# A change to a kernel

A Trainium2 kernel in raw Bass. Each change is traced through the code before it is run; then its result is given, and at the end why.

## The inputs

From the reference program:

~~~python
kernel_name = 'mk_hybrid_d2_jaxref_r8_12bae8'
~~~

The reference program's inputs, by name, type and shape:

~~~text
L0_attn_a_x: float32 [2, 512, 512]
L0_attn_a_w_q: float32 [512, 512]
L0_attn_a_w_k: float32 [512, 512]
L0_attn_a_w_v: float32 [512, 512]
L0_attn_a_w_o: float32 [512, 512]
L0_attn_b_W_in: float32 [2048, 512]
L0_attn_b_conv_w: float32 [1024, 4]
L0_attn_b_conv_b: float32 [1024]
L0_attn_b_W_x: float32 [64, 1024]
L0_attn_b_W_dt: float32 [1024, 32]
L0_attn_b_b_dt: float32 [1024]
L0_attn_b_A_log: float32 [1024, 16]
L0_attn_b_D: float32 [1024]
L0_attn_b_W_out: float32 [512, 1024]
L0_ffn_w_gate: float32 [1376, 512]
L0_ffn_b_gate: float32 [1376]
L0_ffn_w_up: float32 [1376, 512]
L0_ffn_b_up: float32 [1376]
L0_ffn_w_down: float32 [512, 1376]
L0_ffn_b_down: float32 [512]
L1_attn_a_wq: float32 [4096, 512]
L1_attn_a_wk: float32 [1024, 512]
L1_attn_a_wv: float32 [1024, 512]
L1_attn_a_wo: float32 [512, 4096]
L1_attn_b_w_gate: float32 [1376, 512]
L1_attn_b_w_up: float32 [1376, 512]
L1_attn_b_w_down: float32 [512, 1376]
L1_ffn_route_w: float32 [8, 512]
L1_ffn_A: float32 [8, 16, 512]
L1_ffn_Bw: float32 [8, 512, 16]
~~~

## The kernel

This version passes the check below. Parts that the changes do not touch are left out, as marked.

~~~python
from contextlib import ExitStack
import numpy as np
import concourse.bass as bass
from concourse import mybir
F32 = mybir.dt.float32
F32R = mybir.dt.float32r
I32 = mybir.dt.int32
BF16 = mybir.dt.bfloat16
ALU = mybir.AluOpType
ACT = mybir.ActivationFunctionType
AX = mybir.AxisListType
P = 128
B, L, H = 2, 512, 512
TT, HC = L // P, H // P
INTER = 1376
FK = -(-INTER // P)
D_IN, N_ST, R_DT, K_CONV = 1024, 16, 32, 4
DT = D_IN // P
A_HEADS, A_DK = 32, 16
G_KV, G_REP, G_HD = 8, 4, 128
GH = G_KV * G_REP
SYS, IMG = 35, 107
E, R_LORA = 8, 16
EW = E * R_LORA + E
ARENA = 19300
TOPK = INTER // 2
TK_W = [512, 512, INTER - 1024]
LN_EPS, RMS_EPS = 1e-5, 1e-6
RING, RING_IN = 8, 4
HL = L // 2
QS = 8
def unit_names():
    names = [("aq", m) for m in range(HC)] + [("ak", m) for m in range(HC)]
    names += [("av", c) for c in range(HC)] + [("ao", c) for c in range(HC)]
    names += [(w, k) for k in range(FK) for w in ("fg", "fu", "fd")]
    names += [(w, i) for i in range(DT) for w in ("mx", "mg", "mo")]
    names += [("gv", i) for i in range(2 * HC)] + [("gk", g) for g in range(G_KV)]
    names += [(w, h) for h in range(G_KV * G_REP) for w in ("gq", "go")]
    names += [(w, j, c) for j in range(len(TK_W)) for w in ("tg", "tu") for c in range(HC)]
    names += [("td", k) for k in range(FK)]
    return names
UNIT_AT = {n: i for i, n in enumerate(unit_names())}
def schedule():
    s = []
    def ffn(b):
        return [("ffn", b, k) for k in range(FK + 1)]
    def scan(b):
        return [("scan", b, half, i, q) for half in range(2) for i in range(DT) for q in range(N_ST // QS)]
    def back(b):
        return [("mback", b, i) for i in range(DT + 1)]
    def mix(a, c):
        out, done = [], 0
        for n, item in enumerate(a):
            out.append(item)
            want = (n + 1) * len(c) // len(a)
            out += c[done:want]
            done = want
        return out
# ... lines 59 to 69 left out
def item_units(item):
# ... lines 71 to 83 left out
    if kind == "gqa":
        out = [("gv", i) for i in range(2 * HC)] + [("gk", 0), ("gq", 0)]
        for h in range(G_KV * G_REP):
            if h + 1 < G_KV * G_REP:
                if (h + 1) % G_REP == 0:
                    out.append(("gk", (h + 1) // G_REP))
                out.append(("gq", h + 1))
            if h % G_REP == 0 and h:
                out += [("go", h - G_REP + r) for r in range(G_REP)]
        return out + [("go", G_KV * G_REP - G_REP + r) for r in range(G_REP)]
# ... lines 94 to 96 left out
def columns(widths):
    at, out = 0, {}
    for name, w in widths:
        out[name] = (at, at + w)
        at += w
    return out, at
CONST, CONST_W = columns([("ident", P), ("mask", P), ("key_scale", P), ("cos", L), ("sin", L), ("rev", E)])
SMALL, SMALL_W = columns([("b_gate", FK), ("b_up", FK), ("conv_w", DT * K_CONV), ("conv_b", DT), ("b_dt", DT), ("D", DT),
                          ("A_log", DT * N_ST), ("W_x", DT * 64), ("W_dt", D_IN), ("route_A", HC * (E * R_LORA + E)), ("Bw", H)])
SEMS = """const_in small_in bdown_in x_in x_out unit_in_0 unit_in_1 unit_in_2 unit_in_3
unit_hi unit_split unit_used consts_ready eps_set negA_exp dve_step act_step x_added
ln_stat ln_sqrt ln_rows ln_turned ln_hi ln_lo
a_proj a_hi a_lo a_stack_out_0 a_stack_out_1 a_stack_in_0 a_stack_in_1 a_v a_v_kept a_scores a_shift a_exp
a_turned a_pT_act a_pT_dve a_values a_normed o_turned o_hi o_lo a_out
f_gate f_up f_gated f_mul f_split f_acc
m_proj m_pad_zero m_pad m_conv m_silu m_ssm m_ssm_kept m_rms_in m_rms_sqrt m_rows m_turned m_rows_kept m_bc_out m_bc_in
# ... lines 113 to 118 left out
def added_by_row(items):
    per = dict(attn_out=TT, gqa=TT * G_KV, lora=TT, topk=TT)
    total, done = 0, {}
    for it in items:
        n = per.get(it[0], 0)
        if it[0] == "ffn" and it[2] == FK or it[0] == "mback" and it[2] == DT:
            n = TT
        total += n
        done[it[1]] = total if n else done.get(it[1], 0)
    return done
def hybrid_layers(nc, x_d, units_d, const_d, small_d, bdown_d, out_d):
# ... lines 130 to 137 left out
    with ExitStack() as ctx:
        def sb(name, shape, dt=F32):
            return ctx.enter_context(nc.sbuf_tensor(name, shape, dt))
        s = {n: ctx.enter_context(nc.semaphore(n)) for n in SEMS}
# ... lines 142 to 153 left out
        x = sb("x_sb", [P, B, TT, H])
        hT_hi = sb("hT_hi", [P, B, HC, L], F32R)
        hT_lo = sb("hT_lo", [P, B, HC, L], F32R)
        w_in = sb("w_in", [P, RING_IN, 512])
        w_hi = sb("w_hi", [P, RING, 512], F32R)
        w_lo = sb("w_lo", [P, RING, 512], F32R)
        stat = sb("stat", [P, TT, 6])
        mv = sb("mv", [P, TT, 2])
        sd = sb("sd", [P, TT])
        f_g = sb("f_g", [P, 512])
        f_s = sb("f_s", [P, 512])
        f_hi = sb("f_hi", [P, 2, 512], F32R)
        f_lo = sb("f_lo", [P, 2, 512], F32R)
        areas = {"rows": (nc.sbuf_base, TT * H)}
        areas["stages"] = (nc.sbuf_base + 4 * TT * H, ARENA)
        cuts = {}
        def cut(stage, words, parts=1, dt=F32):
            at = cuts.get(stage, 0)
            cuts[stage] = at + words
            base, size = areas["rows" if stage in ("n", "l") else "stages"]
            assert cuts[stage] <= size, (stage, cuts[stage])
            t = nc.alloc_sbuf_tensor_at(f"{stage}_{at}", [P, words * 4 // mybir.dt.size(dt)], dt, offset=base + 4 * at, align_bytes=4)
            return t[:, :] if parts == 1 else t[:, :].rearrange("p (a c) -> p a c", a=parts)
        xn = cut("n", TT * H, TT)
        a_hi, a_lo = cut("a", 1024, 2, F32R), cut("a", 1024, 2, F32R)
        a_v = cut("a", TT * H, TT)
        a_q, a_k = cut("a", 1024, 2, F32R), cut("a", 1024, 2, F32R)
        a_p, a_pT = cut("a", 1024, 2), cut("a", 1024, 2)
        a_o = cut("a", TT * H, TT)
        a_oT_hi, a_oT_lo = cut("a", HC * L, HC, F32R), cut("a", HC * L, HC, F32R)
        a_max, a_shift = cut("a", 8), cut("a", 8)
        a_sum, a_inv = cut("a", 16), cut("a", 8)
        m_xs = cut("m", DT * L, DT)
        cuts["m_front"] = cuts["m"]
        m_bc = cut("m", 2 * N_ST * HL, 2 * N_ST)
        m_e, m_l, m_v = cut("m", HL), cut("m", HL), cut("m", HL)
        m_dt, m_dtx = cut("m", 2 * HL, 2), cut("m", 2 * HL, 2)
        m_dA, m_u, m_hc = cut("m", 4 * HL, 4), cut("m", 4 * HL, 4), cut("m", 4 * HL, 4)
        m_h = cut("m", 4 * HL, 4)
        m_last = cut("m", DT * N_ST)
        m_pad = cut("m_front", 2 * 516, 2)
        m_acc = cut("m_front", 1024, 2)
        m_ssmT = cut("m", 512)
        m_ssm, m_sq = cut("m_front", TT * 64, TT), cut("m_front", TT * 64, TT)
        m_rms = cut("m_front", 3 * TT)
        g_v = cut("g", TT * 1024, TT)
        g_sw, g_t1, g_t2, g_qk = cut("g", 512), cut("g", 512), cut("g", 512), cut("g", 512)
        g_k0_hi, g_k0_lo = cut("g", P, 1, F32R), cut("g", P, 1, F32R)
        g_k_hi, g_k_lo = cut("g", 512, 1, F32R), cut("g", 512, 1, F32R)
        g_q_hi, g_q_lo = cut("g", 1024, 2, F32R), cut("g", 1024, 2, F32R)
        g_s0 = cut("g", P)
        g_pr = cut("g", 1024, 2)
        g_pT = cut("g", TT * L, TT)
        g_a_hi, g_a_lo = cut("g", G_REP * L, G_REP, F32R), cut("g", G_REP * L, G_REP, F32R)
        g_max, g_sh, g_sum, g_inv = cut("g", TT), cut("g", TT), cut("g", TT), cut("g", TT)
# ... lines 209 to 219 left out
        ps = ctx.enter_context(nc.psum_tensor("ps", [P, 8, 512], F32))
        def col(name, lo=0, hi=None):
            a, b = (CONST if name in CONST else SMALL)[name]
            t = const if name in CONST else small
            return t[:, a + lo:(a + hi if hi is not None else b)]
        def across(ap, n):
            return ap.unsqueeze(ap.ndim).broadcast_to(list(ap.shape) + [n])
        ident = col("ident")
        stack_d = nc.dram_tensor("stack_scratch", (B, 2, A_HEADS, 4, A_DK, L), F32, kind="Internal").ap()
        bc_d = nc.dram_tensor("bc_scratch", (B, 2 * N_ST, L), F32, kind="Internal").ap()
        def counting(eng, step=None):
            made, seen, uses = {}, {}, {}
            def did(ins, sem=None):
                sem = step if sem is None else sem
                ins.then_inc(sem, 1)
                made[sem.name] = made.get(sem.name, 0) + 1
                eng.wait_ge(sem, made[sem.name])
            def need(sem, k=1):
                seen[sem.name] = seen.get(sem.name, 0) + k
                eng.wait_ge(sem, seen[sem.name])
            def reuse(name, sem, depth=1, step=1):
                uses[name] = uses.get(name, 0) + 1
                if uses[name] > depth:
                    eng.wait_ge(sem, step * (uses[name] - depth))
            def f_reuse():
                uses["f"] = uses.get("f", 0) + 1
                if uses["f"] > 2:
                    eng.wait_ge(s["unit_used"], down_units[uses["f"] - 3] + 1)
            def skip_f():
                uses["f"] = uses.get("f", 0) + 1
            return dict(did=did, need=need, reuse=reuse, f_reuse=f_reuse, skip_f=skip_f)
        block = ctx.enter_context(nc.Block())
        @block.sync
        def _(sp):
# ... lines 254 to 260 left out
            def load_units(upto):
                while at["u"] < min(upto, len(order)):
                    u = at["u"]
                    if u >= RING_IN:
                        sp.wait_ge(s["unit_split"], u - RING_IN + 1)
                    sp.dma_start(w_in[:, u % RING_IN], units_d[UNIT_AT[order[u]]]).then_inc(unit_in[u % RING_IN], 16)
                    at["u"] += 1
            def load_bc(b, half):
                for r in range(0, 2 * N_ST, 4):
                    sp.dma_start(m_bc[:, r:r + 4], bc_d[b, r:r + 4, half * HL:(half + 1) * HL].partition_broadcast(P))\
                        .then_inc(s["m_bc_in"], 16)
            for n, it in enumerate(items):
                nxt = first_unit[n] + len(item_units(it))
                b = it[1]
                if it[0] == "attn_qkv":
                    load_units(first_unit[n] + 2 * HC)
                    for qk in range(2):
                        for m in range(HC):
                            for part, sem, src in ((0, s["a_hi"], a_hi), (1, s["a_lo"], a_lo)):
                                c["need"](sem)
                                for r in range(2):
                                    slot = 2 * part + r if qk == 0 else 2 * r + part
                                    for h in range(8):
                                        sp.dma_start(stack_d[b, qk, 8 * m + h, slot], src[h * A_DK:(h + 1) * A_DK, m % 2].bitcast(F32))\
                                            .then_inc(stack_out[m % 2], 16)
                    load_units(nxt)
# ... lines 287 to 312 left out
        def _(pool):
            c = counting(pool)
            at = {"u": 0}
            def split_units(upto):
                while at["u"] < min(upto, len(order)):
                    u = at["u"]
                    raw, r = w_in[:, u % RING_IN], u % RING
                    pool.wait_ge(unit_in[u % RING_IN], 16 * (u // RING_IN + 1))
                    if u >= RING:
                        pool.wait_ge(s["unit_used"], u - RING + 1)
                    c["did"](nc.gpsimd.tensor_scalar(w_hi[:, r], raw, 1.0, 1.0, ALU.mult, ALU.mult), s["unit_hi"])
                    c["did"](nc.gpsimd.tensor_tensor(w_lo[:, r], raw, w_hi[:, r].bitcast(F32), ALU.subtract), s["unit_split"])
                    at["u"] += 1
            for n, it in enumerate(items):
                if it[0] == "scan":
# ... lines 328 to 333 left out
                    for st in range(q * QS, (q + 1) * QS, 2):
                        c["reuse"]("m_u", s["m_h"], 2, 2)
                        slot = st // 2 % 2 * 2
                        c["did"](nc.gpsimd.tensor_tensor(m_u[:, slot:slot + 2], m_dtx[:, i % 2].unsqueeze(1).broadcast_to([P, 2, HL]),
# ... lines 338 to 341 left out
        def _(pe):
            c = counting(pe)
            need = c["need"]
            T = nc.tensor
            drains, drained = {}, {}
            at = {"u": 0, "owed": 0, "stacks": [0, 0]}
            def claim(bank, sem):
                if bank in drained:
                    pe.wait_ge(*drained[bank])
                drains[sem.name] = drains.get(sem.name, 0) + 1
                drained[bank] = (sem, drains[sem.name])
                return ps[:, bank]
            def mm(out, lhsT, rhs, start, stop, sem=None):
                ins = T.matmul(out, lhsT, rhs, start=start, stop=stop)
                if sem is not None:
                    ins.then_inc(sem, 1)
                elif at["owed"]:
                    ins.then_inc(s["unit_used"], at["owed"])
                    at["owed"] = 0
            def mm3(out, lhi, llo, rhi, rlo, start, stop, sem=None):
                mm(out, llo, rhi, start, False)
                mm(out, lhi, rlo, False, False)
                mm(out, lhi, rhi, False, stop, sem)
            def turn(out, in_, sem=None):
                ins = T.transpose(out, in_, ident)
                if sem is not None:
                    ins.then_inc(sem, 1)
            def unit(name, ahead=0):
                u = at["u"] + ahead
                assert order[u] == name, (order[u], name)
                pe.wait_ge(s["unit_split"], u + 1)
                return w_hi[:, u % RING], w_lo[:, u % RING]
            def release(k=1):
                at["u"] += k
                at["owed"] += k
            def project(bank_ap, name, b, sem):
                hi, lo = unit(name)
                for k in range(HC):
                    w = slice(k * P, (k + 1) * P)
                    mm3(bank_ap, hi[:, w], lo[:, w], hT_hi[:, b, k], hT_lo[:, b, k], k == 0, k == HC - 1,
                        sem if k == HC - 1 else None)
                release()
            def rows(bank_ap, names, src_hi, src_lo, t, width, sem):
                for k in range(HC):
                    hi, lo = unit(names[k], k)
                    w = slice(t * P, (t + 1) * P)
                    mm3(bank_ap[:, 0:width], src_hi[:, k, w], src_lo[:, k, w], hi[:, 0:width], lo[:, 0:width],
                        k == 0, k == HC - 1, sem if k == HC - 1 else None)
            def turn_tiles(src, turned, drain):
                for k in range(HC):
                    o = claim(k, drain)
                    for t in range(TT):
                        turn(o[:, t * P:(t + 1) * P], src[:, t, k * P:(k + 1) * P], turned if t == TT - 1 else None)
            def ln(b):
                need(s["ln_rows"], TT)
                turn_tiles(xn, s["ln_turned"], s["ln_lo"])
                need(s["ln_lo"], HC)
            def attn_qkv(b):
                for w in ("aq", "ak"):
                    for m in range(HC):
                        project(claim(4 + m % 2, s["a_lo"]), (w, m), b, s["a_proj"])
                for t in range(TT):
                    rows(claim(t, s["a_v_kept"]), [("av", k) for k in range(HC)], hT_hi[:, b], hT_lo[:, b], t, H, s["a_v"])
                release(HC)
                need(s["a_v_kept"], TT)
            def attn_heads(b):
                steps = A_HEADS * TT
                for n in range(steps + 3):
                    if n < steps:
                        j, h, t = n // 8, n // 4 % 2, n % 4
                        if n % 8 == 0:
                            at["stacks"][j % 2] += 32
                            pe.wait_ge(stack_in[j % 2], at["stacks"][j % 2])
                        k = slice(64 * h, 64 * h + 64)
                        mm(claim(n % 3, s["a_exp"]), a_q[k, j % 2, t * P:(t + 1) * P], a_k[k, j % 2, :], True, True, s["a_scores"])
                    if 2 <= n < steps + 2:
                        m = n - 2
                        need(s["a_exp"])
                        o = claim(3 + m % 2, s["a_pT_act"] if m % 2 else s["a_pT_dve"])
                        for kt in range(TT):
                            turn(o[:, kt * P:(kt + 1) * P], a_p[:, m % 2, kt * P:(kt + 1) * P], s["a_turned"] if kt == TT - 1 else None)
                    if n >= 3:
                        m = n - 3
                        j, h, t = m // 8, m // 4 % 2, m % 4
                        need(s["a_pT_act"] if m % 2 else s["a_pT_dve"])
                        if m % 8 == 0:
                            claim(6 + j % 2, s["a_normed"])
                        at_o, at_v = (t * 2 + h) * A_DK, (2 * j + h) * A_DK
                        for kt in range(TT):
                            mm(ps[:, 6 + j % 2, at_o:at_o + A_DK], a_pT[:, m % 2, kt * P:(kt + 1) * P],
                               a_v[:, kt, at_v:at_v + A_DK], kt == 0, kt == TT - 1, s["a_values"] if kt == TT - 1 else None)
            def attn_out(b):
                need(s["a_normed"], A_HEADS // 2)
                turn_tiles(a_o, s["o_turned"], s["o_lo"])
                need(s["o_lo"], HC)
                for t in range(TT):
                    rows(claim(4 + t % 2, s["x_added"]), [("ao", k) for k in range(HC)], a_oT_hi, a_oT_lo, t, H, s["a_out"])
                release(HC)
            def down(name, k, last, split, acc, kp=P):
                need(split)
                hi, lo = unit(name)
                for t in range(TT):
                    if k == 0:
                        claim(t, s["x_added"])
                    w = slice(t * P, (t + 1) * P)
                    mm3(ps[:, t], f_hi[0:kp, k % 2, w], f_lo[0:kp, k % 2, w], hi[0:kp], lo[0:kp], k == 0, k == last,
                        acc if k == last else None)
                release()
            def ffn(b, k):
                if k < FK:
                    project(claim(4, s["f_gated"]), ("fg", k), b, s["f_gate"])
                    project(claim(5, s["f_mul"]), ("fu", k), b, s["f_up"])
                if k:
                    down(("fd", k - 1), k - 1, FK - 1, s["f_split"], s["f_acc"])
            def mfront(b):
                for i in range(DT):
                    project(claim(4 + i % 2, s["m_pad"]), ("mx", i), b, s["m_proj"])
                need(s["m_silu"], DT)
                claim(6, s["m_ssm_kept"])
                for t in range(TT):
                    for i in range(DT):
                        mm(ps[:, 6, t * 64:(t + 1) * 64], m_xs[:, i, t * P:(t + 1) * P], col("W_x", i * 64, (i + 1) * 64),
                           i == 0, i == DT - 1, s["m_ssm"] if (t, i) == (TT - 1, DT - 1) else None)
                need(s["m_rows"])
                o = claim(7, s["m_rows_kept"])
                for t in range(TT):
                    turn(o[0:64, t * P:(t + 1) * P], m_ssm[:, t], s["m_turned"] if t == TT - 1 else None)
                need(s["m_rows_kept"])
            def scan(b, half, i, q):
                def time_step(i):
                    mm(claim(6, s["m_dt_clip"])[:, 0:HL], col("W_dt", i * P, (i + 1) * P)[0:R_DT],
                       m_ssmT[0:R_DT, half * HL:(half + 1) * HL], True, True, s["m_dt_pre"])
                if (i, q) == (0, 0):
                    time_step(0)
                if q == 0:
                    claim(7, s["m_y_kept"])
                for st in range(q * QS, (q + 1) * QS, 2):
                    need(s["m_hc"])
                    slot = st // 2 % 2 * 2
                    mm(ps[:, 7], ident, m_hc[:, slot:slot + 2].rearrange("p a t -> p (a t)"), st == 0, st == N_ST - 2, s["m_y"])
                if q == 0 and i + 1 < DT:
                    time_step(i + 1)
            def mback(b, i):
                if i < DT:
                    project(claim(4 + i % 2, s["f_gated"]), ("mg", i), b, s["f_gate"])
                    drains[s["f_mul"].name] += 1
                if i:
                    down(("mo", i - 1), i - 1, DT - 1, s["f_split"], s["f_acc"])
            def gqa(b):
# ... lines 491 to 497 left out
                def scores(h, t):
                    w = (t + 1) * P
                    o = claim(1 + t % 3, s["g_exp"])
                    q_hi, q_lo = g_q_hi[:, h % 2, t * P:w], g_q_lo[:, h % 2, t * P:w]
                    if t == 0:
                        mm3(o[:, 0:P], q_hi, q_lo, g_k0_hi, g_k0_lo, True, True, s["g_scores"])
                    else:
                        mm3(o[:, 0:w], q_hi, q_lo, g_k_hi[:, 0:w], g_k_lo[:, 0:w], True, False)
                        mm(o[:, t * P:w], ident_r[:, :], mask_r[:, :], False, True, s["g_scores"])
                def turns(h, t):
                    need(s["g_p"])
                    o = claim(4 + t % 2, s["g_pT_act"] if t % 2 else s["g_pT_dve"])
                    for kt in range(t + 1):
                        turn(o[:, kt * P:(kt + 1) * P], g_pr[:, t % 2, kt * P:(kt + 1) * P], s["g_turned"] if kt == t else None)
                def values(h):
                    need(s["g_pT_act"], 2)
                    need(s["g_pT_dve"], 2)
                    o = claim(6, s["g_lo"])
                    for kt in range(TT):
                        mm(o[:, kt * P:], g_v[:, kt, h // G_REP * P:(h // G_REP + 1) * P], g_pT[:, kt, kt * P:],
                           kt == 0, kt == TT - 1, s["g_values"] if kt == TT - 1 else None)
                def out_rows(g):
                    need(s["g_lo"], G_REP)
                    for t in range(TT):
                        o = claim(7 if t % 2 else 0, s["x_added"])
                        for r in range(G_REP):
                            hi, lo = unit(("go", g * G_REP + r), r)
                            w = slice(t * P, (t + 1) * P)
                            mm3(o, g_a_hi[:, r, w], g_a_lo[:, r, w], hi, lo, r == 0, r == G_REP - 1,
                                s["g_out"] if r == G_REP - 1 else None)
                    release(G_REP)
                for h in range(GH):
# ... lines 530 to 544 left out
                    turns(h, 2)
                    if h % G_REP == 0 and h:
                        out_rows(h // G_REP - 1)
                    turns(h, 3)
                values(GH - 1)
                out_rows(G_KV - 1)
            def lora(b):
                for t in range(TT):
                    o = claim(4 + t // 2, s["l_read"]) if t % 2 == 0 else ps[:, 4 + t // 2]
                    a, w = t % 2 * EW, slice(t * P, (t + 1) * P)
                    for k in range(HC):
                        mm3(o[:, a:a + EW], hT_hi[:, b, k, w], hT_lo[:, b, k, w], ra_hi[:, k * EW:(k + 1) * EW],
                            ra_lo[:, k * EW:(k + 1) * EW], k == 0, k == HC - 1, s["l_h"] if k == HC - 1 and t % 2 else None)
                need(s["l_wh"])
                o = claim(6, s["l_kept"])
                for t in range(TT):
                    turn(o[:, t * P:(t + 1) * P], l_wh[:, t], s["l_turned"] if t == TT - 1 else None)
                need(s["l_kept"])
                for t in range(TT):
                    mm(claim(t, s["x_added"]), l_whT[:, t * P:(t + 1) * P], col("Bw"), True, True, s["l_out"])
            def topk(b):
                for j, w in enumerate(TK_W):
# ... lines 567 to 571 left out
                for k in range(FK + 1):
                    if k < FK:
                        kp = min(P, INTER - k * P)
                        o = claim(4 + k % 2, s["k_lo"])
                        for t in range(TT):
                            turn(o[0:kp, t * P:(t + 1) * P], k_s[:, t, k * P:k * P + kp], s["k_turned"] if t == TT - 1 else None)
                    if k:
                        down(("td", k - 1), k - 1, FK - 1, s["k_lo"], s["k_acc"], min(P, INTER - (k - 1) * P))
            stages = dict(ln=ln, attn_qkv=attn_qkv, attn_heads=attn_heads, attn_out=attn_out, ffn=ffn, mfront=mfront,
                          scan=scan, mback=mback, gqa=gqa, lora=lora, topk=topk)
            pe.wait_ge(s["const_in"], 16)
            pe.wait_ge(s["small_in"], 16)
            pe.wait_ge(s["consts_ready"], 1)
            for it in items:
                stages[it[0]](*it[1:])
        @block.scalar
        def _(act):
            c = counting(act, s["act_step"])
            did, need, reuse = c["did"], c["need"], c["reuse"]
            A = nc.scalar.activation
            heads_done = {"a": 0, "g": 0}
            def ln(b):
                need(s["ln_stat"])
                did(A(sd[:, :], mv[:, :, 1], ACT.Sqrt, bias=eps[:, 0:1]), s["ln_sqrt"])
                for k in range(HC):
                    need(s["ln_turned"])
                    did(A(hT_hi[:, b, k], ps[:, k], ACT.Copy), s["ln_hi"])
            def attn_qkv(b):
                for m in range(2 * HC):
                    need(s["a_proj"])
                    reuse(f"a_hi{m % 2}", stack_out[m % 2], 1, 32 * 16)
                    did(A(a_hi[:, m % 2], ps[:, 4 + m % 2], ACT.Copy), s["a_hi"])
                for t in range(TT):
                    need(s["a_v"])
                    did(A(a_v[:, t], ps[:, t], ACT.Copy), s["a_v_kept"])
            def attn_heads(b):
                base = heads_done["a"]
                for n in range(A_HEADS * TT + 2):
                    if n < A_HEADS * TT:
                        need(s["a_shift"])
                        reuse("a_p", s["a_turned"], 2)
                        if n % 8 == 0:
                            reuse("a_sum", s["a_normed"], 2)
                        did(A(a_p[:, n % 2], ps[:, n % 3], ACT.Exp, bias=a_shift[:, n % 4:n % 4 + 1], scale=A_DK ** -0.5,
                              accum_out=a_sum[:, n % 16:n % 16 + 1]), s["a_exp"])
                    m = n - 2
                    if m >= 0 and m % 2:
                        act.wait_ge(s["a_turned"], base + m + 1)
                        if base + m >= 2:
                            act.wait_ge(s["a_values"], base + m - 1)
                        did(A(a_pT[:, 1], ps[:, 4], ACT.Copy), s["a_pT_act"])
                heads_done["a"] += A_HEADS * TT
            def attn_out(b):
                for k in range(HC):
                    need(s["o_turned"])
                    did(A(a_oT_hi[:, k], ps[:, k], ACT.Copy), s["o_hi"])
            def ffn(b, k):
                if k < FK:
                    need(s["f_gate"])
                    reuse("f_g", s["f_mul"])
                    did(A(f_g[:, :], ps[:, 4], ACT.Silu, bias=col("b_gate", k, k + 1)), s["f_gated"])
            def mfront(b):
                need(s["m_pad_zero"])
                for i in range(DT + 1):
                    if i < DT:
                        need(s["m_proj"])
                        reuse("m_pad", s["m_conv"], 2)
                        did(A(m_pad[:, i % 2, K_CONV - 1:K_CONV - 1 + L], ps[:, 4 + i % 2], ACT.Copy), s["m_pad"])
                    if i:
                        need(s["m_conv"])
                        did(A(m_xs[:, i - 1], m_acc[:, (i - 1) % 2], ACT.Silu), s["m_silu"])
                need(s["m_rms_in"])
                did(A(m_rms, m_rms, ACT.Sqrt, bias=eps[:, 1:2]), s["m_rms_sqrt"])
                need(s["m_turned"])
                did(A(m_ssmT[0:64, :], ps[0:64, 7], ACT.Copy), s["m_rows_kept"])
            def scan(b, half, i, q):
                def time_step(i):
                    need(s["m_dt_pre"])
                    reuse("m_e", s["m_dt_sub"])
                    bias = col("b_dt", i, i + 1)
                    did(A(m_e, ps[:, 6, 0:HL], ACT.Abs, bias=bias))
                    did(A(m_e, m_e, ACT.Exp, scale=-1.0), s["m_dt_exp"])
                    did(A(m_l, m_e, ACT.Ln, bias=1.0), s["m_dt_ln"])
                if (i, q) == (0, 0):
                    time_step(0)
                if q == 0:
                    need(s["m_dtx"])
                for st in range(q * QS, (q + 1) * QS):
                    reuse("m_dA", s["m_h"], 4)
                    did(A(m_dA[:, st % 4], m_dt[:, i % 2], ACT.Exp, scale=negA[:, i * N_ST + st:i * N_ST + st + 1]), s["m_dA"])
                if q == 0 and i + 1 < DT:
                    time_step(i + 1)
            def mback(b, i):
                if i < DT:
                    need(s["f_gate"])
                    reuse("f_g", s["f_mul"])
                    did(A(f_g[:, :], ps[:, 4 + i % 2], ACT.Silu), s["f_gated"])
            def gqa(b):
                for half in range(2):
                    for t in range(TT):
                        need(s["g_v"])
                        did(A(g_v[:, t, half * 512:(half + 1) * 512], ps[:, t], ACT.Copy), s["g_v_kept"])
                def swap(bank, sem):
                    need(sem)
                    reuse("g_sw", s["g_rot"])
                    did(A(g_sw[0:64, :], ps[64:128, bank], ACT.Copy), s["g_swap"])
                    did(A(g_sw[64:128, :], ps[0:64, bank], ACT.Copy), s["g_swap"])
                def exp(t):
                    w = (t + 1) * P
                    need(s["g_shift"])
                    reuse("g_pr", s["g_turned"], 2)
                    did(A(g_pr[:, t % 2, 0:w], g_s0 if t == 0 else ps[:, 1 + t % 3, 0:w], ACT.Exp, bias=g_sh[:, t:t + 1],
                          scale=G_HD ** -0.5, accum_out=g_sum[:, t:t + 1]), s["g_exp"])
                def keep_turned(t):
                    act.wait_ge(s["g_turned"], heads_done["g"] * TT + t + 1)
                    if heads_done["g"]:
                        act.wait_ge(s["g_values"], heads_done["g"])
                    did(A(g_pT[:, 0:t + 1, t * P:(t + 1) * P], ps[:, 4 + t % 2, 0:(t + 1) * P].rearrange("p (a c) -> p a c", c=P),
                          ACT.Copy), s["g_pT_act"])
                def keep_values(h):
                    need(s["g_values"])
                    if h % G_REP == 0:
                        reuse("g_a_hi", s["g_out"], 1, TT)
                    did(A(g_a_hi[:, h % G_REP], ps[:, 6], ACT.Copy), s["g_hi"])
                swap(0, s["g_k"])
                swap(7, s["g_q"])
# ... lines 698 to 712 left out
            def lora(b):
                need(s["l_turned"])
                did(A(l_whT, ps[:, 6], ACT.Copy), s["l_kept"])
            def topk(b):
                lo = 0
# ... lines 718 to 723 left out
                for k in range(FK):
                    kp = min(P, INTER - k * P)
                    need(s["k_turned"])
                    c["f_reuse"]()
                    did(A(f_hi[0:kp, k % 2], ps[0:kp, 4 + k % 2], ACT.Copy), s["k_hi"])
            stages = dict(ln=ln, attn_qkv=attn_qkv, attn_heads=attn_heads, attn_out=attn_out, ffn=ffn, mfront=mfront,
                          scan=scan, mback=mback, gqa=gqa, lora=lora, topk=topk)
            act.wait_ge(s["small_in"], 16)
            act.wait_ge(s["eps_set"], 2)
            did(A(negA[:, :], col("A_log"), ACT.Exp), s["negA_exp"])
            act.wait_ge(s["consts_ready"], 1)
            for it in items:
                if it[0] in ("ffn", "mback"):
# ... lines 737 to 740 left out
        def _(dve):
            c = counting(dve, s["dve_step"])
            did, need, reuse = c["did"], c["need"], c["reuse"]
            V = nc.vector
            done = {"a": 0, "g": 0, "bits": 0}
            def split(hi, lo, src, sem):
                did(V.tensor_copy(hi, src))
                did(V.tensor_tensor(lo, src, hi.bitcast(F32), ALU.subtract), sem)
            def add_rows(b, t, bank):
                did(V.tensor_tensor(x[:, b, t], x[:, b, t], ps[:, bank], ALU.add), s["x_added"])
            def ln(b):
                for t in range(TT):
                    did(V.bn_stats(stat[:, t], x[:, b, t]))
                    did(V.bn_aggr(mv[:, t], stat[:, t]), s["ln_stat"] if t == TT - 1 else None)
                need(s["ln_sqrt"])
                did(V.reciprocal(sd[:, :], sd[:, :]))
                for t in range(TT):
                    did(V.tensor_scalar(xn[:, t], x[:, b, t], mv[:, t, 0:1], sd[:, t:t + 1], ALU.subtract, ALU.mult), s["ln_rows"])
                for k in range(HC):
                    need(s["ln_hi"])
                    did(V.tensor_tensor(hT_lo[:, b, k], ps[:, k], hT_hi[:, b, k].bitcast(F32), ALU.subtract), s["ln_lo"])
            def attn_qkv(b):
                for m in range(2 * HC):
                    need(s["a_hi"])
                    reuse(f"a_lo{m % 2}", stack_out[m % 2], 1, 32 * 16)
                    did(V.tensor_tensor(a_lo[:, m % 2], ps[:, 4 + m % 2], a_hi[:, m % 2].bitcast(F32), ALU.subtract), s["a_lo"])
            def attn_heads(b):
                base = done["a"]
                steps = A_HEADS * TT
                for n in range(steps + 4):
                    if n < steps:
                        r = slice(n % 4, n % 4 + 1)
                        need(s["a_scores"])
                        if n >= 4:
                            dve.wait_ge(s["a_exp"], base + n - 3)
                        did(V.reduce_max(a_max[:, r], ps[:, n % 3], AX.X))
                        did(V.tensor_scalar(a_shift[:, r], a_max[:, r], -A_DK ** -0.5, None, ALU.mult), s["a_shift"])
                    m = n - 2
                    if 0 <= m < steps and m % 2 == 0:
                        dve.wait_ge(s["a_turned"], base + m + 1)
                        if base + m >= 2:
                            dve.wait_ge(s["a_values"], base + m - 1)
                        did(V.tensor_copy(a_pT[:, 0], ps[:, 3]), s["a_pT_dve"])
                    m = n - 4
                    if m >= 0 and m % 8 == 7:
                        j = m // 8
                        dve.wait_ge(s["a_values"], base + m + 1)
                        did(V.reciprocal(a_inv, a_sum[:, j % 2 * 8:j % 2 * 8 + 8]))
                        inv = across(a_inv.rearrange("p (h t) -> p t h", h=2), A_DK)
                        did(V.tensor_tensor(a_o[:, :, 32 * j:32 * j + 32].rearrange("p t (h d) -> p t h d", h=2),
                                            ps[:, 6 + j % 2, 0:128].rearrange("p (t h d) -> p t h d", t=TT, h=2), inv, ALU.mult),
                            s["a_normed"])
                done["a"] += steps
            def attn_out(b):
                for k in range(HC):
                    need(s["o_hi"])
                    did(V.tensor_tensor(a_oT_lo[:, k], ps[:, k], a_oT_hi[:, k].bitcast(F32), ALU.subtract), s["o_lo"])
                for t in range(TT):
                    need(s["a_out"])
                    add_rows(b, t, 4 + t % 2)
            def add_accumulators(b, acc):
                for t in range(TT):
                    need(acc)
                    add_rows(b, t, t)
            def ffn(b, k):
                if k == 0:
                    for t in range(TT):
                        did(V.tensor_tensor(x[:, b, t], x[:, b, t], bdown[:, :], ALU.add))
                if k < FK:
                    need(s["f_gated"])
                    need(s["f_up"])
                    did(V.scalar_tensor_tensor(f_s[:, :], ps[:, 5], col("b_up", k, k + 1), f_g[:, :], ALU.add, ALU.mult), s["f_mul"])
                    c["f_reuse"]()
                    split(f_hi[:, k % 2], f_lo[:, k % 2], f_s[:, :], s["f_split"])
                else:
                    add_accumulators(b, s["f_acc"])
            def mfront(b):
                did(V.memset(m_pad[:, :, 0:K_CONV - 1], 0.0), s["m_pad_zero"])
                for i in range(DT):
                    need(s["m_pad"])
                    if i >= 2:
                        dve.wait_ge(s["m_silu"], b * DT + i - 1)
                    acc = m_acc[:, i % 2]
                    w = [col("conv_w", i * K_CONV + j, i * K_CONV + j + 1) for j in range(K_CONV)]
# ... lines 825 to 832 left out
                for k, (lo, hi) in enumerate(parts):
                    ms = m_rms[:, k * TT:(k + 1) * TT]
                    did(V.reduce_sum(ms, m_sq[:, :, lo:hi], AX.X))
                    did(V.tensor_scalar(ms, ms, 1.0 / (hi - lo), None, ALU.mult), s["m_rms_in"] if k == 2 else None)
                need(s["m_rms_sqrt"])
# ... lines 838 to 841 left out
            def scan(b, half, i, q):
                tokens = slice(half * HL, (half + 1) * HL)
                def time_step(i):
                    need(s["m_dt_exp"])
                    dt = m_dt[:, i % 2]
                    did(V.tensor_scalar(m_v, m_e, 1.0, 1.0, ALU.add, ALU.subtract))
                    did(V.tensor_scalar(dt, ps[:, 6, 0:HL], col("b_dt", i, i + 1), 0.0, ALU.add, ALU.max), s["m_dt_clip"])
                    did(V.tensor_tensor(m_v, m_v, m_e, ALU.subtract))
                    need(s["m_dt_ln"])
                    did(V.tensor_tensor(m_v, m_l, m_v, ALU.subtract), s["m_dt_sub"])
                    did(V.tensor_tensor(dt, dt, m_v, ALU.add))
                    did(V.tensor_tensor(m_dtx[:, i % 2], dt, m_xs[:, i, tokens], ALU.mult), s["m_dtx"])
                if (i, q) == (0, 0):
                    time_step(0)
                for st in range(q * QS, (q + 1) * QS, 2):
                    slot = st // 2 % 2 * 2
                    need(s["m_u"])
                    for r in range(2):
                        need(s["m_dA"])
                        at = i * N_ST + st + r
                        did(V.tensor_tensor_scan(m_h[:, slot + r], m_dA[:, slot + r], m_u[:, slot + r],
                                                 m_last[:, at:at + 1] if half else 0.0, ALU.mult, ALU.add), s["m_h"])
                    reuse("m_hc", s["m_y"], 2)
                    did(V.tensor_tensor(m_hc[:, slot:slot + 2], m_h[:, slot:slot + 2], m_bc[:, N_ST + st:N_ST + st + 2], ALU.mult), s["m_hc"])
                    if half == 0:
                        at = i * N_ST + st
                        did(V.tensor_copy(m_last[:, at:at + 2].unsqueeze(2), m_h[:, slot:slot + 2, HL - 1:HL]))
                if q == 0 and i + 1 < DT:
                    time_step(i + 1)
                need(s["m_y"], QS // 2)
# ... lines 872 to 875 left out
            def mback(b, i):
                if i < DT:
                    need(s["f_gated"])
                    did(V.tensor_tensor(f_s[:, :], m_xs[:, i], f_g[:, :], ALU.mult), s["f_mul"])
                    c["f_reuse"]()
                    split(f_hi[:, i % 2], f_lo[:, i % 2], f_s[:, :], s["f_split"])
                else:
                    add_accumulators(b, s["f_acc"])
            def gqa(b):
                def rope(bank):
                    need(s["g_swap"], 2)
                    did(V.tensor_tensor(g_t1, ps[:, bank], col("cos"), ALU.mult), s["g_cos"])
                    did(V.tensor_tensor(g_t2, g_sw, col("sin"), ALU.mult), s["g_rot"])
                    did(V.tensor_tensor(g_qk, g_t1, g_t2, ALU.add))
                def rope_k():
                    rope(0)
                    if done["g"]:
                        dve.wait_ge(s["g_scores"], done["g"] * TT)
                    split(g_k0_hi, g_k0_lo, g_qk[:, 0:P], None)
                    did(V.tensor_scalar(g_qk[:, 0:SYS], g_qk[:, 0:SYS], 0.5, None, ALU.mult))
                    did(V.tensor_scalar(g_qk[:, SYS:IMG], g_qk[:, SYS:IMG], 1.5, None, ALU.mult))
                    split(g_k_hi, g_k_lo, g_qk, s["g_k_split"])
                def rope_q(h):
                    rope(7)
                    split(g_q_hi[:, h % 2], g_q_lo[:, h % 2], g_qk, s["g_q_split"])
                def shift(t):
                    need(s["g_scores"])
                    src = ps[:, 1 + t % 3, 0:(t + 1) * P]
                    if t == 0:
                        did(V.tensor_tensor(g_s0, src, col("key_scale"), ALU.mult))
                        did(V.tensor_tensor(g_s0, g_s0, col("mask"), ALU.add))
                        src = g_s0
                    did(V.reduce_max(g_max[:, t:t + 1], src, AX.X))
                    did(V.tensor_scalar(g_sh[:, t:t + 1], g_max[:, t:t + 1], -G_HD ** -0.5, None, ALU.mult), s["g_shift"])
                def norm(t):
                    need(s["g_exp"])
                    p = g_pr[:, t % 2, 0:(t + 1) * P]
                    did(V.reciprocal(g_inv[:, t:t + 1], g_sum[:, t:t + 1]))
                    did(V.tensor_scalar(p, p, g_inv[:, t:t + 1], None, ALU.mult), s["g_p"])
                def keep_turned(t):
                    dve.wait_ge(s["g_turned"], done["g"] * TT + t + 1)
                    if done["g"]:
                        dve.wait_ge(s["g_values"], done["g"])
                    did(V.tensor_copy(g_pT[:, 0:t + 1, t * P:(t + 1) * P],
                                      ps[:, 4 + t % 2, 0:(t + 1) * P].rearrange("p (a c) -> p a c", c=P)), s["g_pT_dve"])
                def values_low(h):
                    need(s["g_hi"])
                    did(V.tensor_tensor(g_a_lo[:, h % G_REP], ps[:, 6], g_a_hi[:, h % G_REP].bitcast(F32), ALU.subtract), s["g_lo"])
                def add_group():
                    for t in range(TT):
                        need(s["g_out"])
                        add_rows(b, t, 7 if t % 2 else 0)
# ... lines 928 to 970 left out
            def topk(b):
# ... lines 972 to 982 left out
                with dve.Fori(0, 31) as bit:
                    def step(ins, k):
                        ins.then_inc(s["k_bits"], 1)
                        dve.wait_ge(s["k_bits"], bit * per + (base + k + 1))
                    step(V.tensor_scalar(k_cand, k_t, k_bit, None, ALU.bitwise_or), 0)
                    for t in range(TT):
# ... lines 989 to 1014 left out
            did(V.memset(eps[:, 1:2], RMS_EPS), s["eps_set"])
            dve.wait_ge(s["const_in"], 16)
            dve.wait_ge(s["small_in"], 16)
            dve.wait_ge(s["bdown_in"], 16)
            dve.wait_ge(s["x_in"], 32)
            did(V.tensor_copy(ident_r[:, :], ident))
            did(V.tensor_copy(mask_r[:, :], col("mask")))
            split(ra_hi[:, :], ra_lo[:, :], col("route_A"), None)
            dve.wait_ge(s["negA_exp"], 1)
            did(V.tensor_scalar(negA[:, :], negA[:, :], -1.0, None, ALU.mult), s["consts_ready"])
            for it in items:
                stages[it[0]](*it[1:])
def unit_block(name, w):
    def out_tile(m, rows):
        part = np.zeros((P, H), np.float32)
        part[:rows.shape[0]] = rows
        return part.T.reshape(HC, P, P).transpose(1, 0, 2).reshape(P, HC * P)
    def in_rows(cols):
        part = np.zeros((P, 512), np.float32)
        part[:cols.shape[1], :cols.shape[0]] = cols.T
        return part
# ... lines 1036 to 1055 left out
    def put(name, v):
        c[:, slice(*CONST[name])] = v
# ... lines 1058 to 1061 left out
    inv = np.float32(1.0) / np.float32(10000.0) ** (np.arange(0, G_HD, 2, dtype=np.float32) / np.float32(G_HD))
# ... lines 1063 to 1070 left out
    def put(name, v):
        a, b = SMALL[name]
        c[:v.shape[0], a:b] = v.reshape(v.shape[0], -1)
    def by_tile(v, n):
        pad = np.zeros((n * P,) + v.shape[1:], np.float32)
        pad[:v.shape[0]] = v
        return pad.reshape((n, P) + v.shape[1:]).swapaxes(0, 1)
# ... lines 1078 to 1090 left out
def kernel(**inputs):
# ... lines 1092 to 1102 left out
    args = [nc.dram_tensor(n, a.shape, mybir.dt.from_np(a.dtype), kind="ExternalInput").ap() for n, a in arrays.items()]
    out = nc.dram_tensor("out", (B, L, H), F32, kind="ExternalOutput").ap()
# ... lines 1105 to 1108 left out
~~~

## The check

Each version is built for the chip and then run in the instruction-level simulator with its race detector on. The run must end, and the outputs must be finite and agree with the reference within bounds. A version can fail by a data race, a semaphore race, a deadlock, NaN or inf, wrong values, a read of memory that it has not written, or a refusal by the build. The simulator fills memory that was never written with NaN and refuses most reads of bytes that still belong to an earlier tile. The race detector takes semaphore waits and drains, with what follows from them, as order. Queue order serves between TensorE's matmuls and transposes, except in the row-tile case below; on another engine it does not order a compute instruction's write after an earlier compute instruction's read, whatever the distance. It also counts as data races, when nothing orders them, two engines on one PSUM bank and 32-partition quadrant, reads included; two matmuls from different row tiles of one tiling mode into one bank and quadrant; and two Pool instructions in which different Q7 cores both read or both write the same 16 partitions, the cores being counted from each operand's start partition. A wait on an engine's compute instruction covers its earlier compute instructions. Most reads of SBUF or PSUM bytes last written under another tensor's name are refused, padding included.

## Change 1, to the kernel above

~~~diff
--- before.py
+++ after.py
@@ -22,6 +22,7 @@
 SYS, IMG = 35, 107
 E, R_LORA = 8, 16
 EW = E * R_LORA + E
+A_TURN, A_VALUES = 3, 5
 ARENA = 19300
 TOPK = INTER // 2
 TK_W = [512, 512, INTER - 1024]
@@ -178,7 +179,7 @@
         a_hi, a_lo = cut("a", 1024, 2, F32R), cut("a", 1024, 2, F32R)
         a_v = cut("a", TT * H, TT)
         a_q, a_k = cut("a", 1024, 2, F32R), cut("a", 1024, 2, F32R)
-        a_p, a_pT = cut("a", 1024, 2), cut("a", 1024, 2)
+        a_p, a_pT = cut("a", 2048, 4), cut("a", 3 * 512, 3)
         a_o = cut("a", TT * H, TT)
         a_oT_hi, a_oT_lo = cut("a", HC * L, HC, F32R), cut("a", HC * L, HC, F32R)
         a_max, a_shift = cut("a", 8), cut("a", 8)
@@ -406,30 +407,34 @@
                 need(s["a_v_kept"], TT)
             def attn_heads(b):
                 steps = A_HEADS * TT
-                for n in range(steps + 3):
+                for n in range(steps + A_VALUES):
                     if n < steps:
                         j, h, t = n // 8, n // 4 % 2, n % 4
                         if n % 8 == 0:
                             at["stacks"][j % 2] += 32
                             pe.wait_ge(stack_in[j % 2], at["stacks"][j % 2])
                         k = slice(64 * h, 64 * h + 64)
-                        mm(claim(n % 3, s["a_exp"]), a_q[k, j % 2, t * P:(t + 1) * P], a_k[k, j % 2, :], True, True, s["a_scores"])
-                    if 2 <= n < steps + 2:
-                        m = n - 2
+                        mm(claim(n % 4, s["a_exp"]), a_q[k, j % 2, t * P:(t + 1) * P], a_k[k, j % 2, :], True, True, s["a_scores"])
+                    m = n - A_TURN
+                    if 0 <= m < steps:
                         need(s["a_exp"])
-                        o = claim(3 + m % 2, s["a_pT_act"] if m % 2 else s["a_pT_dve"])
+                        o = claim(4 + m % 3, s["a_pT_act"] if m % 2 else s["a_pT_dve"])
                         for kt in range(TT):
-                            turn(o[:, kt * P:(kt + 1) * P], a_p[:, m % 2, kt * P:(kt + 1) * P], s["a_turned"] if kt == TT - 1 else None)
-                    if n >= 3:
-                        m = n - 3
+                            turn(o[:, kt * P:(kt + 1) * P], a_p[:, m % 4, kt * P:(kt + 1) * P], s["a_turned"] if kt == TT - 1 else None)
+                    m = n - A_VALUES
+                    if m >= 0:
                         j, h, t = m // 8, m // 4 % 2, m % 4
                         need(s["a_pT_act"] if m % 2 else s["a_pT_dve"])
-                        if m % 8 == 0:
-                            claim(6 + j % 2, s["a_normed"])
-                        at_o, at_v = (t * 2 + h) * A_DK, (2 * j + h) * A_DK
+                        if m == 0:
+                            claim(7, s["a_normed"])
+                        if m % 8 == 0 and j > 1:
+                            pe.wait_ge(s["a_normed"], b * A_HEADS // 2 + j - 1)
+                        at_o, at_v = j % 2 * P + (t * 2 + h) * A_DK, (2 * j + h) * A_DK
                         for kt in range(TT):
-                            mm(ps[:, 6 + j % 2, at_o:at_o + A_DK], a_pT[:, m % 2, kt * P:(kt + 1) * P],
+                            mm(ps[:, 7, at_o:at_o + A_DK], a_pT[:, m % 3, kt * P:(kt + 1) * P],
                                a_v[:, kt, at_v:at_v + A_DK], kt == 0, kt == TT - 1, s["a_values"] if kt == TT - 1 else None)
+                drains["a_normed"] += A_HEADS // 2 - 1
+                drained[7] = (s["a_normed"], drains["a_normed"])
             def attn_out(b):
                 need(s["a_normed"], A_HEADS // 2)
                 turn_tiles(a_o, s["o_turned"], s["o_lo"])
@@ -606,20 +611,20 @@
                     did(A(a_v[:, t], ps[:, t], ACT.Copy), s["a_v_kept"])
             def attn_heads(b):
                 base = heads_done["a"]
-                for n in range(A_HEADS * TT + 2):
+                for n in range(A_HEADS * TT + A_TURN + 1):
                     if n < A_HEADS * TT:
                         need(s["a_shift"])
-                        reuse("a_p", s["a_turned"], 2)
+                        reuse("a_p", s["a_turned"], 4)
                         if n % 8 == 0:
                             reuse("a_sum", s["a_normed"], 2)
-                        did(A(a_p[:, n % 2], ps[:, n % 3], ACT.Exp, bias=a_shift[:, n % 4:n % 4 + 1], scale=A_DK ** -0.5,
+                        did(A(a_p[:, n % 4], ps[:, n % 4], ACT.Exp, bias=a_shift[:, n % 4:n % 4 + 1], scale=A_DK ** -0.5,
                               accum_out=a_sum[:, n % 16:n % 16 + 1]), s["a_exp"])
-                    m = n - 2
+                    m = n - A_TURN - 1
                     if m >= 0 and m % 2:
                         act.wait_ge(s["a_turned"], base + m + 1)
-                        if base + m >= 2:
-                            act.wait_ge(s["a_values"], base + m - 1)
-                        did(A(a_pT[:, 1], ps[:, 4], ACT.Copy), s["a_pT_act"])
+                        if base + m >= 3:
+                            act.wait_ge(s["a_values"], base + m - 2)
+                        did(A(a_pT[:, m % 3], ps[:, 4 + m % 3], ACT.Copy), s["a_pT_act"])
                 heads_done["a"] += A_HEADS * TT
             def attn_out(b):
                 for k in range(HC):
@@ -767,28 +772,28 @@
             def attn_heads(b):
                 base = done["a"]
                 steps = A_HEADS * TT
-                for n in range(steps + 4):
+                for n in range(steps + A_VALUES + 1):
                     if n < steps:
                         r = slice(n % 4, n % 4 + 1)
                         need(s["a_scores"])
                         if n >= 4:
                             dve.wait_ge(s["a_exp"], base + n - 3)
-                        did(V.reduce_max(a_max[:, r], ps[:, n % 3], AX.X))
+                        did(V.reduce_max(a_max[:, r], ps[:, n % 4], AX.X))
                         did(V.tensor_scalar(a_shift[:, r], a_max[:, r], -A_DK ** -0.5, None, ALU.mult), s["a_shift"])
-                    m = n - 2
+                    m = n - A_TURN - 1
                     if 0 <= m < steps and m % 2 == 0:
                         dve.wait_ge(s["a_turned"], base + m + 1)
-                        if base + m >= 2:
-                            dve.wait_ge(s["a_values"], base + m - 1)
-                        did(V.tensor_copy(a_pT[:, 0], ps[:, 3]), s["a_pT_dve"])
-                    m = n - 4
+                        if base + m >= 3:
+                            dve.wait_ge(s["a_values"], base + m - 2)
+                        did(V.tensor_copy(a_pT[:, m % 3], ps[:, 4 + m % 3]), s["a_pT_dve"])
+                    m = n - A_VALUES - 1
                     if m >= 0 and m % 8 == 7:
                         j = m // 8
                         dve.wait_ge(s["a_values"], base + m + 1)
                         did(V.reciprocal(a_inv, a_sum[:, j % 2 * 8:j % 2 * 8 + 8]))
                         inv = across(a_inv.rearrange("p (h t) -> p t h", h=2), A_DK)
                         did(V.tensor_tensor(a_o[:, :, 32 * j:32 * j + 32].rearrange("p t (h d) -> p t h d", h=2),
-                                            ps[:, 6 + j % 2, 0:128].rearrange("p (t h d) -> p t h d", t=TT, h=2), inv, ALU.mult),
+                                            ps[:, 7, j % 2 * P:(j % 2 + 1) * P].rearrange("p (t h d) -> p t h d", t=TT, h=2), inv, ALU.mult),
                             s["a_normed"])
                 done["a"] += steps
             def attn_out(b):
~~~

### Trace

1. The hunks, in order.
- Constants `A_TURN, A_VALUES = 3, 5`.
- `a_p` grows to 4 slots (2048 words), `a_pT` to 3 slots (1536 words), stage "a".
- TensorE `attn_heads`: scores go to banks `n % 4` (0 to 3), transposes to `4 + m % 3` (4 to 6) three steps late, value matmuls five steps late into bank 7 alone, columns offset by `j % 2 * P`. The per-pair claim of `6 + j % 2` becomes one claim at `m == 0` plus a wait on `a_normed` for `j > 1`. `drains` and `drained[7]` are patched after the loop.
- ScalarE: `reuse("a_p")` depth 4, Exp from bank `n % 4`, copy of odd `m = n - 4` from bank `4 + m % 3` into `a_pT[:, m % 3]`, `a_values` wait `base + m - 2`.
- VectorE: `reduce_max` from bank `n % 4`, the same copy for even `m`, normalisation at `m = n - 6` reading half of bank 7.

2. Space. Stage "a": `a_hi`, `a_lo` 2048; `a_v` 2048; `a_q`, `a_k` 2048; `a_p` 2048; `a_pT` 1536; `a_o` 2048; `a_oT_hi`, `a_oT_lo` 4096; small cuts 8+8+16+8 = 40. The total is 15912 words against `ARENA = 19300`, 13552 bytes of slack, so the assert in `cut` holds and the arena itself is unchanged.

3. Score banks 0 to 3. Does scores(n) overwrite a bank still being read? `claim(n % 4, s["a_exp"])` records count n+1 for step n and, at step n+4, waits `a_exp >= n+1`. Exp n follows `need(s["a_shift"])`, which follows `reduce_max` n, so both readers are done. Exp and `reduce_max` on one bank are ordered by that same `a_shift`. On first use banks 0 to 3 were last claimed with `a_v_kept`, which `need(s["a_v_kept"], TT)` already covered. Steps n=3 and n=4 use different row tiles (h=0, h=1), but banks 3 and 0; bank 0's earlier writer, step 0, is behind the `a_exp >= 1` wait.

4. `a_p` slots. Exp n writes slot `n % 4`; `reuse("a_p", a_turned, 4)` at n=4 waits `a_turned >= 1`, the transposes of m=0 out of slot 0. In batch 1, n=0 has use 129 and waits 125, turn 124, slot 0; 128 is a multiple of 4, so the slots line up. The transposes wait `need(s["a_exp"])` once per m, count m+1.

5. Transpose banks 4 to 6 and `a_pT`. Turn m claims `4 + m % 3` with the semaphore of its parity; turn m+3 hits the same bank and waits for the copy of m through `drained`. At m=0, 1, 2 the recorded pairs are (`a_pT_dve`,1), (`a_pT_act`,1), (`a_pT_dve`,2). The copy of m waits `a_turned >= base+m+1`. It overwrites `a_pT[:, m % 3]`, last read by values m-3, whose count is base+m-2: the wait matches. At batch 1, base=128: m=0 waits `a_values >= 126` (global 125, local slot 125 % 3 = 2), while slot 0 was last read by local m=126, count 127. Is that a gap? The copy also waits `a_turned >= 129`, a TensorE instruction issued after all values of batch 0, and a wait on an engine's compute instruction covers its earlier compute instructions, so the slot is free.

6. Is there a cycle? TensorE step n needs Exp n-4, Exp n-3, copy n-6 and copy n-5. The copy of m is issued at ScalarE or VectorE step m+4 and needs turn m (TensorE step m+3) and values m-3 (step m+2). ScalarE step m+4 first runs Exp m+4, which needs scores m+4, issued at the head of TensorE step m+4, before values m at step m+5. ScalarE at n=16 waits `a_normed >= 1`, given at VectorE step 13, needing values 7 at TensorE step 12. TensorE at m=16 (n=21) waits `a_normed >= 1`. Every wait points backwards. Loop ends: TensorE n=132 gives values 127, ScalarE n=131 gives copy 127, VectorE n=133 gives norm j=15.

7. Bookkeeping of `a_normed`. The claim adds 1 and the tail adds 15, 16 per batch, equal to the VectorE increments. `drains["a_normed"]` uses the key `sem.name`, set by the claim at m=0. `b * A_HEADS // 2 + j - 1` parses as 16b + j - 1, the norm of pair j-2, which used the same column half. That guards the bytes.

8. Written-bits in bank 7. Each group has four matmuls, `kt == 0` as start, finished before the next group starts. The Trainium skill (PSUM — Partial Sum Buffer) states that a first matmul clears bits over the bank but leaves data, so finished columns of pair j survive pair j+1's starts. Values stay right on that count.

9. Bank 7 read against write. The old code put pairs j and j+1 in banks 6 and 7; now both sit in bank 7, all 128 partitions. Norm j=0 is issued at VectorE step n=13 (m=7): `dve.wait_ge(s["a_values"], base + m + 1)` waits for 8, then `tensor_tensor` reads `ps[:, 7, 0:128]`. Values m=8 is issued at TensorE step n=13 and writes `ps[:, 7, 128:144]`. What does it wait for? `m % 8 == 0 and j > 1` is false for j=1, so no `a_normed` wait. `need(a_pT_dve)` asks for copy 8, issued at VectorE step 12, before the norm. The other waits of step 13 are Exp 9, Exp 10 (behind shift 10, VectorE step 10) and copy 7 on ScalarE. None lies at or after the norm on VectorE, so values 8 is not ordered after the read.

10. Is the read ordered after values 8? The norm waits only for count 8, which is values 0 to 7. VectorE's other TensorE wait in step 13 is `need(s["a_scores"])` for scores 13, issued before values 8 in the same TensorE step; m=9 is odd, so there is no copy and no `a_turned` wait. Nothing orders the two. The Trainium skill (PSUM — Partial Sum Buffer) warns that a TensorE write and a VectorE read on one bank and quadrant collide even at disjoint columns, and the check counts this as a data race. The same happens for every j up to 14, since the wait at pair j+1 reaches only norm j-1.

11. Remaining places. The claim of bank 7 at `m == 0` waits on its prior drain, if there is one, through `claim`, and `drained[7]` then holds the last norm for later stages. The loads of `a_q`, `a_k` and their waits are in lines left out.

12. Weighing. Space, counts and accumulation close and no cycle appears. The unordered pair in bank 7, norm j=0 against values m=8, exists on every schedule and is met at step 13 of the first `attn_heads`. The forecast is a data race by PSUM bank conflict.

Verdict before the run: it fails with a data race (chance of passing: 3 in 100).

### Result

The version failed with a data race.

~~~text
PsumBankConflict: PSUM bank conflict (core 0): DVE READ(ps) and the earlier PE WRITE(ps) both use PSUM bank 7, partitions 0-31, and nothing orders them: the earlier instruction is PE instruction #254 and engine DVE is only synchronized with PE instructions through #246.
Prior Instruction I-5485 :  PE Matmult out=[dt.float32@ps_set+3712:[[4096, 128], [1, 16]]] in=[dt.float32@a_2048_52_set+1568:[[2048, 128], [1, 16]], dt.float32@a_8192_56_set+1408:[[1536, 128], [1, 128]]] start_tensor_calc=False stop_tensor_calc=True tile_size=(128, 128) tile_position=(0, 0)  update:S[a_values]++1
Current Instruction I-26334 : DVE TensorTensor wait:S[dve_step]>=27 out=[dt.float32@a_9728_57_set:[[2048, 128], [512, 4], [1, 32]]] in=[dt.float32@ps_set+3584:[[4096, 128], [1, 128]], dt.float32@a_15904_63_set:[[8, 128], [1, 4], [4, 2], [0, 16]]] op=AluOpType.mult  update:S[a_normed]++1
~~~

## Trying a fix

Steps 9 and 10 found this: the DVE TensorTensor is a norm reading bank 7 at +3584, and PE #254 writes +3712, the other pair's half of bank 7. PE waits only for the norm of pair j-2. It must await norm j-1 before pair j's first value matmul, since no ninth bank remains.

~~~diff
--- before.py
+++ after.py
@@ -428,6 +428,6 @@
                         if m == 0:
                             claim(7, s["a_normed"])
-                        if m % 8 == 0 and j > 1:
-                            pe.wait_ge(s["a_normed"], b * A_HEADS // 2 + j - 1)
+                        if m % 8 == 0 and j:
+                            pe.wait_ge(s["a_normed"], drains["a_normed"] + j - 1)
                         at_o, at_v = j % 2 * P + (t * 2 + h) * A_DK, (2 * j + h) * A_DK
                         for kt in range(TT):
~~~

The claim at m=0 leaves the count at 1 in the first batch, so pair j waits for a_normed >= j, its predecessor's norm. The risk is a deadlock: values 8 in TensorE step 13 now waits for VectorE step 13. That norm needs scores 13, Exp 9 and values 7, all issued earlier. The last such wait, at step 125, has the same shape. Space and tail counts are unchanged. The left-out loads of a_q and a_k remain a small doubt. Chance of passing: 91 in 100.

The patched version passed the check.

The run confirms that the new wait orders neighbouring pairs in bank 7 without a deadlock, and that the three-bank transposes finish both batches; the patched version was not run on a chip. It cures the fault. TensorE gives up overlapping a norm with the next pair's first value matmul and the work queued behind it. "It must" holds only with four score banks and three transpose banks; freeing one would also serve.

## Why change 1 failed

The rule is in the check and in the Trainium skill (PSUM — Partial Sum Buffer): two engines on one bank and quadrant collide even at disjoint columns, so guarding the bytes does not guard the bank. Before the change `claim(6 + j % 2, s["a_normed"])` put neighbouring pairs in different banks, and waiting for norm j-2 was enough.

On a chip, an overlap in time would raise `PSUM_COLLISION` and could corrupt the read (not run).

The trace in hindsight. Steps 9 and 10 decided it: they tested both directions of order between norm j=0 and values m=8. One wording is off: step 1 calls the normalisation's read half of bank 7, and the note on the fix gives the other pair a half too, but each pair has 128 of the bank's 512 columns, a quarter; nothing rests on it. The message bears out step 2's total: `a_15904_63`, 8 words wide, ends at 15912. The gap of 8 between #246 and #254 fits step 10: scores 13, eight TensorE instructions before the last matmul of values 8, is the furthest TensorE instruction that VectorE had waited for. Step 11 left the `a_q` and `a_k` loads open because their lines are left out; the patched version leaves the score matmuls as the change had them, and it passed, so the loads raised nothing in its run. That run also carried step 5's three-bank rotation and the later pairs of step 10 to completion.

To carry over. When two alternating PSUM accumulators are merged into column ranges of one bank, check that each VectorE or ScalarE read is ordered against the matmuls writing the other range. A wait that only guards reuse of the same columns leaves the bank and quadrant shared.
